# A change to a kernel

A Trainium2 kernel in raw Bass. Each change is traced through the code before it is run; then its result is given, and at the end why.

## The inputs

From the reference program:

~~~python
kernel_name = 'mk_seq_postln_d2_jaxref_r8_a2d4ea'
~~~

The reference program's inputs, by name, type and shape:

~~~text
L0_attn_x: float32 [8, 256, 256]
L0_attn_W_in: float32 [1024, 256]
L0_attn_conv_w: float32 [512, 1, 4]
L0_attn_conv_b: float32 [512]
L0_attn_W_out: float32 [256, 512]
L0_attn_W_mlp1: float32 [1024, 256]
L0_attn_W_mlp2: float32 [256, 1024]
L0_ffn_gate_w: float32 [32, 256]
L0_ffn_Wg: float32 [32, 256, 96]
L0_ffn_Wu: float32 [32, 256, 96]
L0_ffn_Wd: float32 [32, 96, 256]
L0_ffn_cWg: float32 [16, 256, 128]
L0_ffn_cWu: float32 [16, 256, 128]
L0_ffn_cWd: float32 [16, 128, 256]
L1_attn_Wq: float32 [256, 2048]
L1_attn_bq: float32 [2048]
L1_attn_Wk: float32 [256, 512]
L1_attn_bk: float32 [512]
L1_attn_Wv: float32 [256, 512]
L1_attn_bv: float32 [512]
L1_attn_Wo: float32 [2048, 256]
L1_attn_bo: float32 [256]
L1_ffn_gate_weight: float32 [16, 256]
L1_ffn_gate_up_weights: float32 [16, 352, 256]
L1_ffn_down_weights: float32 [16, 256, 176]
L1_ffn_shared_gate_up: float32 [704, 256]
L1_ffn_shared_down: float32 [256, 352]
~~~

## The kernel

This version passes the check below. Parts that the changes do not touch are left out, as marked.

~~~python
from contextlib import ExitStack
import numpy as np
import concourse.bass as bass
from concourse import mybir
ALU = mybir.AluOpType
ACT = mybir.ActivationFunctionType
AX_X = mybir.AxisListType.X
F32 = mybir.dt.float32
F32R = mybir.dt.float32r
BF16 = mybir.dt.bfloat16
U32 = mybir.dt.uint32
U16 = mybir.dt.uint16
P = 128
D = 256
DC = D // P
N_TOK = 8 * 256
SEQ = 256
BLK = 512
N_BLK = N_TOK // BLK
BPH = 2
N_HALF = N_BLK // BPH
TT = BLK // P
D_IN = 512
CT = D_IN // P
TAPS = 4
D_MLP = 4 * D
MT = D_MLP // P
# ... lines 28 to 43 left out
def build_program(nc, xT, w_mix, conv_wb, gw0, gw1, moe_w, sel, w_att, att_b, ident_d, outT):
    with ExitStack() as keep:
        stack = [keep]
        def sb(name, shape, dt=F32):
            return stack[-1].enter_context(nc.sbuf_tensor(name, shape, dt))
# ... lines 49 to 60 left out
        n_sqb = sb("n_sqb", [P, DC, BLK])
# ... lines 62 to 84 left out
        W_MIX = DC * 2 * D_IN + CT * D + DC * D_MLP + MT * D
# ... lines 86 to 88 left out
        with ExitStack() as phase:
# ... lines 90 to 92 left out
            hh = [sb(f"hh{i}", [P, DC, BLK], F32R) for i in range(2)]
            hl = [sb(f"hl{i}", [P, DC, BLK], F32R) for i in range(2)]
            yh = sb("yh", [P, CT, BLK], F32R)
# ... lines 96 to 98 left out
        with ExitStack() as tables:
            stack.append(tables)
            cws = sb("cws", [P, HT, NE])
            cpart.append(sb("cpart1", [P, HT, 3, NE], BF16))
            cwt.append(sb("cwt1", [3 * NE, N_HALF, BPH * BLK], BF16))
            with ExitStack() as phase:
                stack.append(phase)
                a_x = sb("a_x", [P, DC, BLK])
                xp = [sb(f"xp{i}", [P, 2, SEQ + TAPS - 1]) for i in range(2)]
                cacc = [sb(f"cacc{i}", [P, 2, SEQ]) for i in range(2)]
                sxc = sb("sxc", [P, BLK])
                sz = [sb(f"sz{i}", [P, BLK]) for i in range(2)]
                yt = sb("yt", [P, BLK])
                yl = sb("yl", [P, CT, BLK], F32R)
                rh = sb("rh", [P, NR, BLK], F32R)
                rl = sb("rl", [P, NR, BLK], F32R)
                a_xr = sb("a_xr", [P, DC, BLK])
                a_x1 = sb("a_x1", [P, DC, BLK])
                stack.pop()
            with ExitStack() as phase:
                stack.append(phase)
                wraw = [sb(f"wraw{i}", [P, WT]) for i in range(2)]
                whl = [(sb(f"wh{i}", [P, WT], F32R), sb(f"wl{i}", [P, WT], F32R)) for i in range(2)]
# ... lines 122 to 149 left out
        ps = keep.enter_context(nc.psum_tensor("ps", [P, 8, BLK], F32))
        STAT = 7
        def f32(ap):
            return ap.bitcast(F32)
# ... lines 154 to 162 left out
        axr_in = sem("axr_in")
# ... lines 164 to 170 left out
        r_hh = sem("r_hh")
        r_hl = sem("r_hl")
        l_r = sem("l_r")
# ... lines 174 to 180 left out
        z_mm = sem("z_mm")
# ... lines 182 to 188 left out
        mix_out = sem("mix_out")
        x1_done = sem("x1_done")
        x01_done = sem("x01_done")
        m1_mm = sem("m1_mm")
        m1_hi = sem("m1_hi")
        m1_lo = sem("m1_lo")
        m2_mm = sem("m2_mm")
# ... lines 196 to 199 left out
        g_lg = sem("g_lg")
# ... lines 201 to 205 left out
        w_in = [sem("w_in0"), sem("w_in1")]
# ... lines 207 to 239 left out
        t_lo = sem("t_lo")
        o_mm = sem("o_mm")
        o_hi = sem("o_hi")
        o_lo = sem("o_lo")
# ... lines 244 to 252 stand in the diff
        LN_OFF = rank[(LN, N_BLK)] - N_BLK
        def ln_rank(k):
            return rank[(LN, k)] if isinstance(k, int) else k + LN_OFF
        def r_of(k):
# ... lines 257 to 263 stand in the diff
        def att_norms(b):
            if isinstance(b, int) and b == 0:
                k = 2 * N_BLK - 2
                return {3: k, 8: k + 1}, {4: k, 11: k + 1}, {7: k, 12: k + 1}
# ... lines 268 to 278 left out
        o_in, o_out, o_m1 = 0, DC * 2 * D_IN, DC * 2 * D_IN + CT * D
# ... lines 280 to 286 left out
        def w_m1_t(c, j):
            return pair(mixh, mixl, o_m1 + c * D_MLP + j * P)
# ... lines 289 to 309 left out
        def product(out, terms, first=True, last=True):
            n = 0
            for (ah_, al_), (bh_, bl_) in terms:
                for a, b in ((ah_, bh_), (ah_, bl_), (al_, bh_)):
                    mm = nc.tensor.matmul(out, a, b, start=first and n == 0, stop=last and n == 3 * len(terms) - 1,
                                          skip_group_check=True)
                    n += 1
            return mm
# ... lines 318 to 321 left out
        def _(sp):
            def mix_load(c):
                if c >= 2:
                    sp.wait_ge(mix_lo, c - 1)
                sp.dma_start(ln_r[c % 2][:].rearrange("p a b -> p (a b)"), w_mix[:, c * RAWW:(c + 1) * RAWW]).then_inc(mix_in[c % 2], 16)
            def x_load(dst, b, done):
                sp.dma_start(dst[:], xT[:, :, b * BLK:(b + 1) * BLK]).then_inc(done, 16)
            x_load(a_x, 0, ax_in)
            mix_load(0)
            mix_load(1)
            sp.dma_start(ident[:], ident_d).then_inc(const_in, 16)
            sp.dma_start(convw[:], conv_wb).then_inc(const_in, 16)
            sp.dma_start(attb[:], att_b).then_inc(const_in, 16)
            sp.dma_start(gwr[:, 0], gw0).then_inc(const_in, 16)
            sp.dma_start(gwr[:, 1], gw1).then_inc(const_in, 16)
            mix_load(2)
            x_load(a_xr, 0, axr_in)
            sp.wait_ge(n_x, rank[(R1, 0)] + 1)
            x_load(a_x, 1, ax_in)
            for c in range(3, N_RAW_A):
                mix_load(c)
            for b in range(1, N_BLK):
# ... lines 344 to 351 stand in the diff
                sp.dma_start(raw[:], w_att[:, bass.ds(c * RAWW, RAWW)]).then_inc(att_in, 16)
            def tile_loads(g, t, s, first=False):
                if not first:
                    sp.wait_ge(w_lo, g - 1)
                sp.dma_start(wraw[s][:], moe_w[t]).then_inc(w_in[s], 16)
                if not first:
                    sp.wait_ge(e_c, BPH * (g - 1))
                sp.dma_start(selt[s][:].bitcast(U16), sel[t]).then_inc(sel_in[s], 16)
            sp.wait_ge(mix_out, N_BLK)
            for half in range(N_HALF):
                for s in range(2):
                    tile_loads(half * TILES_0 + s, s, s, first=half == 0)
                if half:
                    with sp.Fori(1, TILES_0 // 2) as i:
                        for s in range(2):
                            tile_loads(half * TILES_0 + 2 * i + s, sp.snap(2 * i + s), s)
# ... lines 368 to 371 left out
                sp.wait_ge(e_g, 1)
# ... lines 373 to 381 left out
            sp.wait_ge(e_dn, BPH * N_HALF * TILES_0)
            for b in range(N_BLK):
                if b:
                    sp.wait_ge(v_mm, b * VP)
                sp.wait_ge(l_xl, N_BLK + b + 1)
                sp.dma_start(f32(xbh[:]), f32(xh[:, :, b * BLK:(b + 1) * BLK])).then_inc(xb_in, 16)
                sp.dma_start(f32(xbl[:]), f32(xl[:, :, b * BLK:(b + 1) * BLK])).then_inc(xb_in, 16)
            sp.wait_ge(v_mm, N_BLK * VP)
            sp.wait_ge(s_mm, N_BLK * HEADS)
# ... lines 391 to 398 left out
            for b in range(N_BLK):
                sp.wait_ge(n_x, ln_rank(3 * N_BLK + b) + 1)
                sp.dma_start(outT[:, :, b * BLK:(b + 1) * BLK], r_of(3 * N_BLK + b)[:]).then_inc(store, 16)
            sp.wait_ge(store, 16 * N_BLK)
        @block.gpsimd
        def _(pool):
            def norm_sum(n):
                pool.wait_ge(n_sq, n + 1)
                nc.gpsimd.tensor_tensor(n_sumb[:], n_sqb[:, 0], n_sqb[:, 1], ALU.add).then_inc(n_sum, 1)
            def norm_pow(n):
                pool.wait_ge(n_in, n + 1)
                nc.gpsimd.tensor_tensor(n_powb[:], n_inb[:], half_c[:].broadcast_to([P, TT]), ALU.pow).then_inc(n_pow, 1)
            def norm(n):
                norm_sum(n)
                norm_pow(n)
            def ln_sum(k):
                pool.wait_ge(l_r, k + 1)
                pool.wait_ge(n_stat, ln_rank(k))
                nc.gpsimd.tensor_tensor(n_sumb[:], r_of(k)[:, 0], r_of(k)[:, 1], ALU.add).then_inc(l_sum, 1)
            def ln(k):
                ln_sum(k)
                norm(ln_rank(k))
            def y_low(b, ct):
                pool.wait_ge(y_hi, b * CT + ct + 1)
                if b >= 1:
                    pool.wait_ge(mix_out, b)
                nc.gpsimd.tensor_tensor(yl[:, ct], yt[:], f32(yh[:, ct]), ALU.subtract).then_inc(y_lo, 1)
            pool.wait_ge(const_ready, 7)
            norm(rank[(R1, 0)])
# ... lines 428 to 445 stand in the diff
                pool.wait_ge(w_in[s], 8 * (g - s) + 16)
                if not first:
                    pool.wait_ge(e_dn, BPH * (g - 1))
                pool_round(wh[s][:], wraw[s][:]).then_inc(w_hi, 1)
                pool.wait_ge(w_hi, g + 1)
                nc.gpsimd.tensor_tensor(wl[s][:], wraw[s][:], f32(wh[s][:]), ALU.subtract).then_inc(w_lo, 1)
            def att_split(c):
# ... lines 453 to 456 left out
                nc.gpsimd.tensor_tensor(attl[:, at], raw[:], f32(atth[:, at]), ALU.subtract).then_inc(att_lo, 1)
            def first_pairs(phase_d, half):
# ... lines 459 to 463 left out
                for i, k in enumerate(due_norms(phase_d, half)):
# ... lines 465 to 467 left out
                    norm_sum(ln_rank(k))
# ... lines 469 to 483 left out
            ln(2 * N_BLK - 2)
            with pool.Fori(0, N_BLK) as b:
                ln(2 * N_BLK - 1 + b)
# ... lines 487 to 493 left out
            for k in range(4 * N_BLK - BPH, 4 * N_BLK):
                ln(k)
        @block.scalar
        def _(act):
            def mix_split_hi(c):
                act.wait_ge(mix_in[c % 2], 16 * (c // 2 + 1))
                nc.scalar.copy(mixh[:, c * RAWW:(c + 1) * RAWW], ln_r[c % 2][:].rearrange("p a b -> p (a b)")).then_inc(mix_hi, 1)
            def norm_sq(n, x):
                if not isinstance(n, int) or n:
                    act.wait_ge(n_sum, n)
# ... lines 504 to 515 stand in the diff
                else:
                    act.wait_ge(x1_done, b + 1)
                n = rank[(i, b)]
                if n:
                    act.wait_ge(r_hl, r_rank[(i, b)])
                norm_sq(n, a_x if i == R1 else a_x1)
            def ln_sq(k):
                act.wait_ge(l_xc, k + 1)
                norm_sq(ln_rank(k), r_of(k))
            def ln_hi(k, b):
                act.wait_ge(n_x, ln_rank(k) + 1)
                nc.scalar.copy(xh[:, :, cols(b)], r_of(k)[:]).then_inc(l_xh, 1)
            def xp_out(b, ct):
                act.wait_ge(xp_mm, b * CT + ct + 1)
                nc.scalar.copy(xp[ct % 2][:, :, TAPS - 1:], ps[:, 4 + ct % 2].rearrange("p (a t) -> p a t", a=2)).then_inc(xp_ev, 1)
            def z_out(b, ct):
                act.wait_ge(z_mm, b * CT + ct + 1)
                nc.scalar.activation(sz[ct % 2][:], ps[:, 6], ACT.Silu).then_inc(z_ev, 1)
            def xc_act(b, ct):
                act.wait_ge(conv_tap, (b * CT + ct + 1) * TAPS)
                nc.scalar.activation(sxc[:], cacc[ct % 2][:].rearrange("p a t -> p (a t)"), ACT.Silu).then_inc(xc_silu, 1)
            def y_high(b, ct):
                act.wait_ge(y_prod, b * CT + ct + 1)
                if b >= 1:
                    act.wait_ge(mix_out, b)
                nc.scalar.copy(yh[:, ct], yt[:]).then_inc(y_hi, 1)
            def relu(b, j):
                act.wait_ge(m1_mm, b * MT + j + 1)
                if b or j >= NR:
                    act.wait_ge(m2_mm, b * MT + j - NR + 1)
                nc.scalar.activation(rh[:, j % NR], ps[:, 4 + j % 3], ACT.Relu).then_inc(m1_hi, 1)
            def routing_out(u, i):
                ne = E0 if u < N_HALF else E1
                act.wait_ge(g_mm, u * BPH + i + 1)
                nc.scalar.copy(lgt[0:ne, i], ps[0:ne, STAT]).then_inc(g_lt, 1)
            def routing_act(u):
                act.wait_ge(g_dif, u + 1)
                nc.scalar.activation(ex[:], ex[:], ACT.Exp).then_inc(g_exp, 1)
                if u < N_HALF:
                    nc.scalar.activation(sc[:], lg[:], ACT.Exp, scale=-1.0).then_inc(g_exp, 1)
            mix_split_hi(0)
            rms_sq(R1, 0)
            mix_split_hi(1)
            act.wait_ge(const_in, 5 * 16)
            nc.scalar.copy(gwh[:], gwr[:]).then_inc(const_ready, 1)
# ... lines 561 to 603 stand in the diff
                    y_high(0, 3)
                    mix_split_hi(5)
                    mix_split_hi(6)
# ... lines 607 to 613 stand in the diff
                            if j == 1:
# ... lines 615 to 622 stand in the diff
            def step_hi(n, q):
                act.wait_ge(e_t2, n + 1)
                nc.scalar.copy(ah[q][:], t2[q][:]).then_inc(e_ah, 1)
# ... lines 626 to 631 left out
            def sums_out(k0, done):
                act.wait_ge(e_dn, done)
                for q in range(BPH):
                    nc.scalar.copy(r_of(k0 + q)[:], ps[:, 2 * q:2 * q + 2]).then_inc(l_r, 1)
# ... lines 636 to 682 left out
            def head_t(b, h):
                act.wait_ge(t_mm, b * HEADS + h + 1)
                nc.scalar.copy(pth[:], ps[:, 4:6].rearrange("p a (k q) -> p a k q", k=2)).then_inc(t_hi, 1)
# ... lines 686 to 691 left out
            def value(b, g, h):
                act.wait_ge(v_mm, b * VP + g + 1)
                nc.scalar.copy(v_part(vh, g), ps[:, v_bank(b, g)].rearrange("p (t d) -> p t d", t=2)).then_inc(v_hi, 1)
            def att_sums(b):
# ... lines 696 to 698 left out
                ins.then_inc(l_r, 1)
# ... lines 700 to 721 left out
        def _(dve):
# ... lines 723 to 730 left out
            def mix_split_lo(c):
                dve.wait_ge(mix_hi, c + 1)
                o = c * RAWW
                nc.vector.tensor_tensor(mixl[:, o:o + RAWW], ln_r[c % 2][:].rearrange("p a b -> p (a b)"),
                                        f32(mixh[:, o:o + RAWW]), ALU.subtract).then_inc(mix_lo, 1)
            def norm_floor(n, layer):
                dve.wait_ge(n_stat, n + 1)
                if layer:
                    nc.vector.tensor_scalar(n_inb[:], ps[:, STAT, 0:TT], EPS, None, ALU.add).then_inc(n_in, 1)
                else:
                    nc.vector.tensor_scalar(n_inb[:], ps[:, STAT, 0:TT], TINY, None, ALU.max).then_inc(n_in, 1)
            def stat_bc():
                return ps[:, STAT:STAT + 1].broadcast_to([P, DC, BLK])
            def rms_mul(i, b):
                dve.wait_ge(n_bc, rank[(i, b)] + 1)
                x = a_x if i == R1 else a_x1
# ... lines 747 to 754 stand in the diff
            def ln_mul(k):
                dve.wait_ge(n_bc, ln_rank(k) + 1)
                nc.vector.tensor_tensor(r_of(k)[:], r_of(k)[:], stat_bc(), ALU.mult).then_inc(n_x, 1)
            def ln_lo(k, b):
                dve.wait_ge(l_xh, k + 1)
                nc.vector.tensor_tensor(xl[:, :, cols(b)], r_of(k)[:], f32(xh[:, :, cols(b)]), ALU.subtract).then_inc(l_xl, 1)
            def conv(b, ct):
                src, dst = xp[ct % 2], cacc[ct % 2]
                dve.wait_ge(xp_ev, b * CT + ct + 1)
                n = (b * CT + ct) * TAPS
                nc.vector.tensor_scalar(dst[:], src[:, :, TAPS - 1:], convw[:, ct, TAPS - 1:TAPS], convw[:, ct, TAPS:],
                                        ALU.mult, ALU.add).then_inc(conv_tap, 1)
                for k in range(1, TAPS):
                    w = TAPS - 1 - k
                    dve.wait_ge(conv_tap, n + k)
                    nc.vector.scalar_tensor_tensor(out=dst[:], in0=src[:, :, w:w + SEQ], scalar=convw[:, ct, w:w + 1],
                                                   in1=dst[:], op0=ALU.mult, op1=ALU.add).then_inc(conv_tap, 1)
            def prod(b, ct):
                dve.wait_ge(xc_silu, b * CT + ct + 1)
                if b or ct:
                    dve.wait_ge(y_lo, b * CT + ct)
                nc.vector.tensor_tensor(yt[:], sxc[:], sz[ct % 2][:], ALU.mult).then_inc(y_prod, 1)
            def relu_lo(b, j):
                dve.wait_ge(m1_hi, b * MT + j + 1)
                nc.vector.scalar_tensor_tensor(out=rl[:, j % NR], in0=ps[:, 4 + j % 3], scalar=0.0, in1=f32(rh[:, j % NR]),
                                               op0=ALU.max, op1=ALU.subtract).then_inc(m1_lo, 1)
            def advance(table, n=1000):
                for _ in range(n):
                    if next(table, None) is None:
                        return
# ... lines 785 to 787 left out
            def routing_dve(u):
# ... lines 789 to 796 left out
                nc.vector.tensor_copy(lg[:, :, 0:ne], ps[:, STAT, 0:HT * ne].rearrange("p (t e) -> p t e", t=HT)).then_inc(g_lg, 1)
# ... lines 798 to 801 left out
                dve.wait_ge(g_lg, u + 1)
# ... lines 803 to 805 left out
                nc.vector.tensor_tensor(ex[:], lg[:], bc(lmx[:]), ALU.subtract).then_inc(g_dif, 1)
# ... lines 807 to 872 left out
                for i, c in enumerate((cw, cws) if layer == 0 else (cw,)):
                    for part in range(3):
                        if part < 2:
# ... lines 876 to 878 left out
                            link(nc.vector.tensor_tensor(c[:], c[:], cpart[i][:, :, part], ALU.subtract))
# ... lines 880 to 888 left out
            norm_floor(rank[(R1, 0)], False)
            rms_mul(R1, 0)
            mix_split_lo(1)
            dve.wait_ge(const_ready, 7)
            nc.vector.tensor_tensor(gwl[:], gwr[:], f32(gwh[:]), ALU.subtract).then_inc(gwl_ready, 1)
# ... lines 894 to 952 stand in the diff
                                norm_floor(rank[(R1, b + 2)], False)
                            if j == 5:
# ... lines 955 to 965 stand in the diff
            def tile_dve(g, between=None, i0=0):
                for q in range(BPH):
                    n = BPH * g + q
# ... lines 969 to 975 left out
                    nc.vector.tensor_tensor(al[q][:], t2[q][:], f32(ah[q][:]), ALU.subtract).then_inc(e_al, 1)
                    if between:
                        between(i0 + q)
            def experts(phase_d, half):
                g0 = first_tile(phase_d, half)
                due = due_norms(phase_d, half)
                def between(i):
                    j, at = divmod(i - 2, 4)
                    if 0 <= j < len(due):
                        k = due[j]
                        if at == 0:
                            ln_center(k)
# ... lines 988 to 1000 left out
                table = routing_dve(2 * phase_d + 1) if half == 0 else None
# ... lines 1002 to 1023 left out
            def head_q(b, h):
                dve.wait_ge(q_hi, b * HEADS + h + 1)
                nc.vector.scalar_tensor_tensor(out=ql[h % 2][:], in0=ps[:, q_bank(b, h)], scalar=attb[:, h:h + 1], in1=f32(qh[h % 2][:]),
                                               op0=ALU.add, op1=ALU.subtract).then_inc(q_lo, 1)
# ... lines 1028 to 1037 left out
            def head_t(b, h):
                dve.wait_ge(t_hi, b * HEADS + h + 1)
                nc.vector.tensor_tensor(ptl[:].rearrange("p a k q -> p a (k q)"), ps[:, 4:6], f32(pth[:]).rearrange("p a k q -> p a (k q)"), ALU.subtract).then_inc(t_lo, 1)
            def head_o(b, h):
                dve.wait_ge(o_hi, b * HEADS + h + 1)
                nc.vector.scalar_tensor_tensor(out=ol[:], in0=ps[:, 7], scalar=attb[:, HEADS + KV + h // GRP:HEADS + KV + h // GRP + 1], in1=f32(oh[:]),
                                               op0=ALU.add, op1=ALU.subtract).then_inc(o_lo, 1)
            def kv_k(b, k):
                dve.wait_ge(k_hi, b * KV + k + 1)
                nc.vector.scalar_tensor_tensor(out=kl[k % 2][:], in0=ps[:, 6], scalar=attb[:, HEADS + k:HEADS + k + 1], in1=f32(kh[k % 2][:]),
                                               op0=ALU.add, op1=ALU.subtract).then_inc(k_lo, 1)
            def value(b, g, h):
                dve.wait_ge(v_hi, b * VP + g + 1)
                nc.vector.tensor_tensor(v_part(vl, g), ps[:, v_bank(b, g)].rearrange("p (t d) -> p t d", t=2),
                                        f32(v_part(vh, g)), ALU.subtract).then_inc(v_lo, 1)
            def attention(b, first=False, last=False):
                mean, var, factor = att_norms(b)
                table = routing_dve(2) if last else None
# ... lines 1056 to 1083 left out
        def _(pe):
            def norm_stat(n):
                pe.wait_ge(n_sum, n + 1)
                if not isinstance(n, int) or n:
                    pe.wait_ge(n_x, n)
                for t in range(TT):
                    mm = nc.tensor.matmul(ps[:, STAT, t:t + 1], n_sumb[:, t * P:(t + 1) * P], mean_w[:, 0:1], start=True, stop=True,
                                          skip_group_check=True)
                mm.then_inc(n_stat, 1)
            def norm_bc(n):
                pe.wait_ge(n_pow, n + 1)
                for t in range(TT):
                    mm = nc.tensor.matmul(ps[:, STAT, t * P:(t + 1) * P], n_powb[:, t:t + 1].broadcast_to([P, P]), ident[:],
                                          start=True, stop=True, skip_group_check=True)
                mm.then_inc(n_bc, 1)
            def ln_mean(k):
                pe.wait_ge(l_sum, k + 1)
                pe.wait_ge(n_x, ln_rank(k))
                nc.tensor.matmul(ps[:, STAT], mean_w[:], n_sumb[:], start=True, stop=True).then_inc(l_mean, 1)
            def project(b, ct, kind):
                bank = (4 + ct % 2) if kind == 0 else 6
                n = b * CT + ct
                if kind == 0 and n >= 2:
                    pe.wait_ge(xp_ev, n - 1)
                if kind == 1 and n >= 1:
                    pe.wait_ge(z_ev, n)
                if ct == 0 and b >= 2:
                    pe.wait_ge(m1_lo, (b - 1) * MT)
                product(ps[:, bank], [(w_in_t(c, kind * CT + ct), (hh[0][:, c], hl[0][:, c])) for c in range(DC)])\
                    .then_inc(z_mm if kind else xp_mm, 1)
            def mix_product(b, ct):
                pe.wait_ge(y_lo, b * CT + ct + 1)
                if b and ct == 0:
                    pe.wait_ge(x1_done, b)
                for m in range(DC):
                    mm = product(ps[:, m], [(w_out_t(ct, m), (yh[:, ct], yl[:, ct]))], first=ct == 0, last=ct == CT - 1)
                if ct == CT - 1:
                    mm.then_inc(mix_out, 1)
            def mlp_up(b, j):
                n = b * MT + j
                if n >= 3:
                    pe.wait_ge(m1_lo, n - 2 if j >= 3 else b * MT)
                if j < 2 and b + 1 < N_BLK:
# ... lines 1127 to 1133 stand in the diff
                    pe.wait_ge(l_r, b)
                for m in range(DC):
                    mm = product(ps[:, 2 + m], [(w_m2_t(j, m), (rh[:, j % NR], rl[:, j % NR]))], first=j == 0, last=j == MT - 1)
                mm.then_inc(m2_mm, 1)
            def routing_logits(u, i):
                layer, half = divmod(u, N_HALF)
                ne = E0 if layer == 0 else E1
                pe.wait_ge(gwl_ready, 1)
                pe.wait_ge(l_xl, 2 * layer * N_BLK + half * BPH + i + 1)
                if i:
                    pe.wait_ge(g_lt, u * BPH + i)
                else:
                    pe.wait_ge(n_x, ROUTE_AFTER[u])
                b = half * BPH + i
                product(ps[0:ne, STAT], [((gwh[:, layer, c, 0:ne], gwl[:, layer, c, 0:ne]),
                                          (xh[:, c, b * BLK:(b + 1) * BLK], xl[:, c, b * BLK:(b + 1) * BLK])) for c in range(DC)])\
                    .then_inc(g_mm, 1)
            def routing_columns(u):
                ne = E0 if u < N_HALF else E1
                pe.wait_ge(g_lt, (u + 1) * BPH)
                for t in range(HT):
                    mm = nc.tensor.transpose(ps[:, STAT, t * ne:(t + 1) * ne], lgt[0:ne, t // TT, (t % TT) * P:(t % TT + 1) * P], ident[0:ne, 0:ne])
                mm.then_inc(g_col, 1)
            pe.wait_ge(const_ready, 7)
            norm_stat(rank[(R1, 0)])
# ... lines 1159 to 1165 stand in the diff
                    mix_product(b, 0)
                    mix_product(b, 1)
                    if b >= 1:
# ... lines 1169 to 1204 stand in the diff
                    pe.wait_ge(r_hl, r_rank[(R2, b)] + 1)
                    for j in range(MT + 2):
                        if j < MT:
# ... lines 1208 to 1217 stand in the diff
                    pe.wait_ge(g_cwt, tr_count(u, i))
                for t in range(HT):
                    mm = nc.tensor.transpose(ps[0:3 * NE, STAT].bitcast(BF16)[:, t * P:(t + 1) * P],
                                             cpart[i][:, t].rearrange("p a e -> p (a e)"), ident_b[:])
# ... lines 1222 to 1227 left out
            def down(n, s, q):
                pe.wait_ge(e_al, n + 1)
                for m in range(DC):
                    o = 2 * D + m * P
                    mm = product(ps[:, 2 * q + m], [(pair(wh[s], wl[s], o), (ah[q][:], al[q][:]))], first=False, last=True)
                mm.then_inc(e_dn, 1)
            def tile_pe(g, s, half, table, first=False, before=None, after=None, i0=0):
                pe.wait_ge(w_lo, g + 1)
                for q in range(BPH):
# ... lines 1237 to 1253 left out
                    nc.tensor.matmul(ps[:, 6], selt[s][:], cwt[table][:, half, q * BLK:(q + 1) * BLK], start=True, stop=True).then_inc(e_c, 1)
            def experts(phase_d, half):
# ... lines 1256 to 1262 left out
                def after(i):
# ... lines 1264 to 1268 left out
                    if i == 1:
                        pe.wait_ge(l_r, k0)
# ... lines 1271 to 1431 left out
def att_schedule(b, first, last, k=None, v=None, q=None, s=None, mx=None, exp=None, norm=None, sums=None,
# ... lines 1433 to 1435 left out
    def do(step, h):
        if step and (h < HEADS or not last):
            step(*at(h))
# ... lines 1439 to 1447 left out
    if first:
        for h in range(-3, 0):
# ... lines 1450 to 1457 left out
            if h >= -2:
                do(s, h + 2)
                do(mx, h + 2)
            if h == -1 and v:
                v(b, 1, h)
    for h in range(HEADS):
# ... lines 1464 to 1472 left out
        else:
            do(q, h + 3)
        y_step(h)
        do(exp, h + 1)
        do(norm, h + 1)
        if sums and h == 0 and not first:
            sums(b - 1)
        if o:
# ... lines 1481 to 1493 stand in the diff
        if y:
            y(b, HEADS - 1)
        if sums:
# ... lines 1497 to 1571 left out
~~~

## The check

Each version is built for the chip and then run in the instruction-level simulator with its race detector on. The run must end, and the outputs must be finite and agree with the reference within bounds. A version can fail by a data race, a semaphore race, a deadlock, NaN or inf, wrong values, a read of memory that it has not written, or a refusal by the build. The simulator fills memory that was never written with NaN and refuses most reads of bytes that still belong to an earlier tile. The race detector takes semaphore waits and drains, with what follows from them, as order. Queue order serves between TensorE's matmuls and transposes, except in the row-tile case below; on another engine it does not order a compute instruction's write after an earlier compute instruction's read, whatever the distance. It also counts as data races, when nothing orders them, two engines on one PSUM bank and 32-partition quadrant, reads included; two matmuls from different row tiles of one tiling mode into one bank and quadrant; and two Pool instructions in which different Q7 cores both read or both write the same 16 partitions, the cores being counted from each operand's start partition. A wait on an engine's compute instruction covers its earlier compute instructions. Most reads of SBUF or PSUM bytes last written under another tensor's name are refused, padding included.

## Change 1, to the kernel above

~~~diff
--- before.py
+++ after.py
@@ -244,9 +244,10 @@
         y_mm = sem("y_mm")
         store = sem("store")
         R1, R2, LN = "first", "second", "layer"
+        LAST = N_BLK - 1
         order = [(R1, 0), (R1, 1)]
         for b in range(N_BLK):
-            order += [(LN, b - 1)] * (b >= 1) + [(R2, b)] + [(R1, b + 2)] * (b + 2 < N_BLK)
+            order += [(LN, b - 1)] * (b >= 1) + [(R2, b)] * (b < LAST) + [(R1, b + 2)] * (b + 2 < N_BLK) + [(R2, LAST)] * (b == LAST - 1)
         order += [(LN, k) for k in range(N_BLK - 1, 4 * N_BLK)]
         rank = {norm: n for n, norm in enumerate(order)}
         r_rank = {norm: n for n, norm in enumerate(x for x in order if x[0] != LN)}
@@ -257,7 +258,11 @@
             if not isinstance(k, int):
                 return ln_r[0]
             return ln_r[{2 * N_BLK - 2: 1, 2 * N_BLK - 1: 0}.get(k, 0 if 2 * N_BLK <= k < 3 * N_BLK else k % 2)]
-        ROUTE_AFTER = {0: ln_rank(N_BLK - 2) + 1, 1: ln_rank(N_BLK - 1) + 1, 2: ln_rank(3 * N_BLK - 3) + 1, 3: ln_rank(3 * N_BLK - 1) + 1}
+        ROUTE_AFTER = {0: rank[(R2, LAST - 1)] + 1, 1: ln_rank(N_BLK - 1) + 1, 2: ln_rank(3 * N_BLK - 3) + 1, 3: ln_rank(3 * N_BLK - 1) + 1}
+        def res(b):
+            return a_x if b == LAST else a_xr
+        def h_of(b):
+            return (hh[0], hl[0]) if b == LAST else (hh[1], hl[1])
         def due_norms(phase_d, half):
             k0 = (3 if phase_d else 1) * N_BLK
             return [k0, k0 + 1] if half else [k0 - 1]
@@ -344,8 +349,9 @@
                 if b + 1 < N_BLK:
                     sp.wait_ge(n_x, rank[(R1, b)] + 1)
                     x_load(a_x, b + 1, ax_in)
-                sp.wait_ge(l_r, b)
-                x_load(a_xr, b, axr_in)
+                if b < LAST:
+                    sp.wait_ge(l_r, b)
+                    x_load(a_xr, b, axr_in)
             def att_load(c):
                 if not isinstance(c, int):
                     sp.wait_ge(att_lo, c)
@@ -428,18 +434,21 @@
             norm(rank[(R1, 1)])
             for ct in range(CT):
                 y_low(0, ct)
-            for b in range(N_BLK):
+            def second(b):
+                pool.wait_ge(x1_done, b + 1)
+                norm_sum(rank[(R2, b)])
+                nc.gpsimd.tensor_tensor(res(b)[:], res(b)[:], a_x1[:], ALU.add).then_inc(x01_done, 1)
+                norm_pow(rank[(R2, b)])
+            for b in range(LAST):
                 if b >= 1:
                     ln(b - 1)
-                pool.wait_ge(x1_done, b + 1)
-                norm_sum(rank[(R2, b)])
-                nc.gpsimd.tensor_tensor(a_xr[:], a_xr[:], a_x1[:], ALU.add).then_inc(x01_done, 1)
-                norm_pow(rank[(R2, b)])
+                second(b)
                 for ct in range(CT):
-                    if b + 1 < N_BLK:
-                        y_low(b + 1, ct)
+                    y_low(b + 1, ct)
                 if b + 2 < N_BLK:
                     norm(rank[(R1, b + 2)])
+            second(LAST)
+            ln(LAST - 1)
             def pool_round(out, x):
                 return nc.gpsimd.tensor_tensor(out, x, one_c[:].broadcast_to(list(x.shape)), ALU.mult)
             def tile_split(g, s, first=False):
@@ -504,12 +513,13 @@
                 nc.scalar.activation(n_sqb[:], x[:], ACT.Square).then_inc(n_sq, 1)
             def rms_hi(i, b):
                 act.wait_ge(n_x, rank[(i, b)] + 1)
-                w = 0 if i == R1 else 1
                 if i == R1 and b >= 1:
                     act.wait_ge(z_mm, b * CT)
-                if i == R2 and b >= 1:
+                if i == R2 and b == LAST:
+                    act.wait_ge(z_mm, N_BLK * CT)
+                elif i == R2 and b >= 1:
                     act.wait_ge(m1_mm, b * MT)
-                nc.scalar.copy(hh[w][:], n_sqb[:]).then_inc(r_hh, 1)
+                nc.scalar.copy((hh[0] if i == R1 else h_of(b)[0])[:], n_sqb[:]).then_inc(r_hh, 1)
             def rms_sq(i, b):
                 if i == R1:
                     act.wait_ge(ax_in, 16 * (b + 1))
@@ -561,43 +571,36 @@
             nc.scalar.copy(ident_r[:], ident[:]).then_inc(const_ready, 1)
             nc.scalar.copy(ident_b[:], ident[:]).then_inc(const_ready, 1)
             rms_hi(R1, 0)
-            for b in range(-1, N_BLK):
+            for b in range(-1, N_BLK - 1):
                 if b >= 1:
                     ln_sq(b - 1)
                 if b >= 0:
                     rms_sq(R2, b)
-                nxt = b + 1 < N_BLK
                 if b < 0:
                     mix_split_hi(2)
                     rms_sq(R1, 1)
-                if nxt:
-                    xp_out(b + 1, 0)
-                    z_out(b + 1, 0)
+                xp_out(b + 1, 0)
+                z_out(b + 1, 0)
                 if b < 0:
                     mix_split_hi(3)
                 if b >= 1:
                     ln_hi(b - 1, b - 1)
-                if b == N_BLK - 1:
-                    for i in range(BPH):
-                        routing_out(0, i)
-                if nxt:
-                    xp_out(b + 1, 1)
-                    xc_act(b + 1, 0)
-                    z_out(b + 1, 1)
-                    y_high(b + 1, 0)
+                xp_out(b + 1, 1)
+                xc_act(b + 1, 0)
+                z_out(b + 1, 1)
+                y_high(b + 1, 0)
                 if b >= 0:
                     rms_hi(R2, b)
                 if b < 0:
                     mix_split_hi(4)
-                if nxt:
-                    xp_out(b + 1, 2)
-                    xc_act(b + 1, 1)
-                    z_out(b + 1, 2)
-                    y_high(b + 1, 1)
-                    xp_out(b + 1, 3)
-                    xc_act(b + 1, 2)
-                    z_out(b + 1, 3)
-                    y_high(b + 1, 2)
+                xp_out(b + 1, 2)
+                xc_act(b + 1, 1)
+                z_out(b + 1, 2)
+                y_high(b + 1, 1)
+                xp_out(b + 1, 3)
+                xc_act(b + 1, 2)
+                z_out(b + 1, 3)
+                y_high(b + 1, 2)
                 if b < 0:
                     rms_hi(R1, 1)
                     xc_act(0, 3)
@@ -607,7 +610,7 @@
                 else:
                     for j in range(MT):
                         relu(b, j)
-                        if j == 0 and nxt:
+                        if j == 0:
                             xc_act(b + 1, 3)
                             y_high(b + 1, 3)
                         if b + 2 < N_BLK:
@@ -615,8 +618,21 @@
                                 rms_sq(R1, b + 2)
                             if j == 5:
                                 rms_hi(R1, b + 2)
-                        if b == N_BLK - 1 and j == 1:
-                            routing_act(0)
+                        else:
+                            if j < BPH:
+                                routing_out(0, j)
+                            if j == 4:
+                                rms_sq(R2, LAST)
+                            if j == 5:
+                                routing_act(0)
+                            if j == 7:
+                                rms_hi(R2, LAST)
+            for j in range(MT):
+                relu(LAST, j)
+                if j == 2:
+                    ln_sq(LAST - 1)
+                if j == 6:
+                    ln_hi(LAST - 1, LAST - 1)
             def step_silu(n, q):
                 act.wait_ge(e_g, n + 1)
                 nc.scalar.activation(sg[q][:], ps[:, 4], ACT.Silu).then_inc(e_sg, 1)
@@ -747,8 +763,8 @@
                 nc.vector.tensor_tensor(n_sqb[:], x[:], stat_bc(), ALU.mult).then_inc(n_x, 1)
             def rms_lo(i, b):
                 dve.wait_ge(r_hh, r_rank[(i, b)] + 1)
-                w = 0 if i == R1 else 1
-                nc.vector.tensor_tensor(hl[w][:], n_sqb[:], f32(hh[w][:]), ALU.subtract).then_inc(r_hl, 1)
+                high, low = (hh[0], hl[0]) if i == R1 else h_of(b)
+                nc.vector.tensor_tensor(low[:], n_sqb[:], f32(high[:]), ALU.subtract).then_inc(r_hl, 1)
             def ln_center(k):
                 dve.wait_ge(l_mean, k + 1)
                 nc.vector.tensor_tensor(r_of(k)[:], r_of(k)[:], stat_bc(), ALU.subtract).then_inc(l_xc, 1)
@@ -894,59 +910,58 @@
             rms_lo(R1, 0)
             mix_split_lo(2)
             dve.wait_ge(pad_zero, 2)
-            for b in range(-1, N_BLK):
-                nxt = b + 1 < N_BLK
+            def mlp_sum(b):
+                dve.wait_ge(m2_mm, (b + 1) * MT)
+                dve.wait_ge(x01_done, b + 1)
+                nc.vector.tensor_tensor(r_of(b)[:], ps[:, 2:4], res(b)[:], ALU.add).then_inc(l_r, 1)
+            def mixer_sum(b):
+                dve.wait_ge(mix_out, b + 1)
+                if b < LAST:
+                    dve.wait_ge(axr_in, 16 * (b + 1))
+                nc.vector.tensor_tensor(a_x1[:], ps[:, 0:2], res(b)[:], ALU.add).then_inc(x1_done, 1)
+            for b in range(-1, LAST):
                 if b >= 1:
-                    dve.wait_ge(m2_mm, b * MT)
-                    dve.wait_ge(x01_done, b)
-                    nc.vector.tensor_tensor(r_of(b - 1)[:], ps[:, 2:4], a_xr[:], ALU.add).then_inc(l_r, 1)
+                    mlp_sum(b - 1)
                     ln_center(b - 1)
                 if b >= 0:
-                    dve.wait_ge(mix_out, b + 1)
-                    dve.wait_ge(axr_in, 16 * (b + 1))
-                    nc.vector.tensor_tensor(a_x1[:], ps[:, 0:2], a_xr[:], ALU.add).then_inc(x1_done, 1)
+                    mixer_sum(b)
                 if b >= 1:
                     norm_floor(ln_rank(b - 1), True)
-                if nxt:
-                    conv(b + 1, 0)
+                conv(b + 1, 0)
                 if b >= 1:
                     ln_mul(b - 1)
-                if b == N_BLK - 1:
-                    table = routing_dve(0)
-                    advance(table, 1)
                 if b >= 0:
                     norm_floor(rank[(R2, b)], False)
                 if b < 0:
                     norm_floor(rank[(R1, 1)], False)
                     mix_split_lo(3)
-                if nxt:
-                    conv(b + 1, 1)
+                conv(b + 1, 1)
                 if b >= 0:
                     rms_mul(R2, b)
                 else:
                     rms_mul(R1, 1)
-                if nxt:
-                    prod(b + 1, 0)
+                prod(b + 1, 0)
                 if b >= 1:
                     ln_lo(b - 1, b - 1)
                 if b >= 0:
                     rms_lo(R2, b)
                 if b < 0:
                     mix_split_lo(4)
-                if nxt:
-                    conv(b + 1, 2)
-                    prod(b + 1, 1)
-                    conv(b + 1, 3)
-                    prod(b + 1, 2)
+                conv(b + 1, 2)
+                prod(b + 1, 1)
+                conv(b + 1, 3)
+                prod(b + 1, 2)
                 if b < 0:
                     rms_lo(R1, 1)
                     prod(0, 3)
                     mix_split_lo(5)
                     mix_split_lo(6)
                 else:
+                    if b == LAST - 1:
+                        table = routing_dve(0)
                     for j in range(MT):
                         relu_lo(b, j)
-                        if j == 0 and nxt:
+                        if j == 0:
                             prod(b + 1, 3)
                         if b + 2 < N_BLK:
                             if j == 3:
@@ -955,11 +970,32 @@
                                 rms_mul(R1, b + 2)
                             if j == 6:
                                 rms_lo(R1, b + 2)
-                        if b == N_BLK - 1:
-                            advance(table, 2 if j < 2 else 7)
-            dve.wait_ge(m2_mm, N_BLK * MT)
-            dve.wait_ge(x01_done, N_BLK)
-            nc.vector.tensor_tensor(r_of(N_BLK - 1)[:], ps[:, 2:4], a_xr[:], ALU.add).then_inc(l_r, 1)
+                        else:
+                            if j == 2:
+                                advance(table, 1)
+                            if j == 3:
+                                mixer_sum(LAST)
+                            if j == 4:
+                                advance(table, 2)
+                            if j == 5:
+                                norm_floor(rank[(R2, LAST)], False)
+                            if j == 6:
+                                rms_mul(R2, LAST)
+                            if j == 7:
+                                rms_lo(R2, LAST)
+            mlp_sum(LAST - 1)
+            for j in range(MT):
+                relu_lo(LAST, j)
+                if j == 1:
+                    ln_center(LAST - 1)
+                if j == 3:
+                    norm_floor(ln_rank(LAST - 1), True)
+                if j == 5:
+                    ln_mul(LAST - 1)
+                if j == 6:
+                    ln_lo(LAST - 1, LAST - 1)
+                advance(table, 5 if j < 5 else 3)
+            mlp_sum(LAST)
             advance(table)
             for i in range(2):
                 routing_table(0, i)
@@ -1127,7 +1163,7 @@
                     pe.wait_ge(xp_ev, (b + 2) * CT - 1 + j)
                 if j == 2 and b + 1 < N_BLK:
                     pe.wait_ge(z_ev, (b + 2) * CT)
-                product(ps[:, 4 + j % 3], [(w_m1_t(c, j), (hh[1][:, c], hl[1][:, c])) for c in range(DC)]).then_inc(m1_mm, 1)
+                product(ps[:, 4 + j % 3], [(w_m1_t(c, j), (h_of(b)[0][:, c], h_of(b)[1][:, c])) for c in range(DC)]).then_inc(m1_mm, 1)
             def mlp_down(b, j):
                 pe.wait_ge(m1_lo, b * MT + j + 1)
                 if b and j == 0:
@@ -1159,7 +1195,7 @@
             norm_bc(rank[(R1, 0)])
             pe.wait_ge(mix_lo, 2)
             pe.wait_ge(r_hl, 1)
-            for b in range(-1, N_BLK):
+            for b in range(-1, LAST):
                 if b >= 0:
                     if b == 0:
                         pe.wait_ge(mix_lo, 3)
@@ -1169,36 +1205,21 @@
                         ln_mean(b - 1)
                     mix_product(b, 2)
                     mix_product(b, 3)
-                    if b + 1 < N_BLK:
-                        pe.wait_ge(r_hl, r_rank[(R1, b + 1)] + 1)
-                nxt = b + 1 < N_BLK
-                if nxt:
-                    project(b + 1, 0, 0)
+                    pe.wait_ge(r_hl, r_rank[(R1, b + 1)] + 1)
+                project(b + 1, 0, 0)
                 if b >= 1:
                     norm_stat(ln_rank(b - 1))
-                if nxt:
-                    project(b + 1, 0, 1)
+                project(b + 1, 0, 1)
                 if b >= 1:
                     norm_bc(ln_rank(b - 1))
-                if nxt:
-                    project(b + 1, 1, 0)
-                if b == N_BLK - 1:
-                    for i in range(BPH):
-                        routing_logits(0, i)
-                    routing_columns(0)
+                project(b + 1, 1, 0)
                 n = rank[(R2, b)] if b >= 0 else rank[(R1, 1)]
-                if b < N_BLK - 1:
-                    norm_stat(n)
-                if nxt:
-                    project(b + 1, 1, 1)
-                if b == N_BLK - 1:
-                    pe.wait_ge(g_lg, 1)
-                    norm_stat(n)
+                norm_stat(n)
+                project(b + 1, 1, 1)
                 norm_bc(n)
-                if nxt:
-                    for ct in range(2, CT):
-                        project(b + 1, ct, 0)
-                        project(b + 1, ct, 1)
+                for ct in range(2, CT):
+                    project(b + 1, ct, 0)
+                    project(b + 1, ct, 1)
                 if b >= 0:
                     if b == 0:
                         pe.wait_ge(mix_lo, N_RAW_A)
@@ -1208,10 +1229,36 @@
                             mlp_up(b, j)
                         if j >= 2:
                             mlp_down(b, j - 2)
-                        if b + 2 < N_BLK and j == 3:
-                            norm_stat(rank[(R1, b + 2)])
-                        if b + 2 < N_BLK and j == 5:
-                            norm_bc(rank[(R1, b + 2)])
+                        if b + 2 < N_BLK:
+                            if j == 3:
+                                norm_stat(rank[(R1, b + 2)])
+                            if j == 5:
+                                norm_bc(rank[(R1, b + 2)])
+                        else:
+                            if j < BPH:
+                                routing_logits(0, j)
+                            if j == 2:
+                                routing_columns(0)
+                            if j in (2, 3):
+                                for ct in range(2):
+                                    mix_product(LAST, 2 * (j - 2) + ct)
+                            if j == 5:
+                                pe.wait_ge(g_lg, 1)
+                                norm_stat(rank[(R2, LAST)])
+                            if j == 7:
+                                norm_bc(rank[(R2, LAST)])
+            pe.wait_ge(r_hl, r_rank[(R2, LAST)] + 1)
+            for j in range(MT + 2):
+                if j < MT:
+                    mlp_up(LAST, j)
+                if j >= 2:
+                    mlp_down(LAST, j - 2)
+                if j == 1:
+                    ln_mean(LAST - 1)
+                if j == 3:
+                    norm_stat(ln_rank(LAST - 1))
+                if j == 5:
+                    norm_bc(ln_rank(LAST - 1))
             def routing_transposes(u, i):
                 pe.wait_ge(g_part, tr_count(u, i) + 1)
                 if i:
@@ -1481,13 +1528,13 @@
             o(b, h)
         if new_k:
             do(q, h + 3)
-        do(s, h + 2)
-        do(mx, h + 2)
         if v and h % GRP == 2:
             if h < 8:
                 v(b, 2 + h // GRP, h)
             elif not last:
                 v(b + 1, h // GRP - 2, h)
+        do(s, h + 2)
+        do(mx, h + 2)
         if end:
             end(h)
     if last:
~~~

### Trace

1. The hunks in order, with N_BLK = 4 and LAST = 3.
- `order`: (R2, 3) moves before (LN, 2). `ROUTE_AFTER[0]` changes, and `res` and `h_of` are new: the residual of block 3 is `a_x`, and its R2 split is in `hh[0]`/`hl[0]`.
- SP: no `a_xr` load for block 3.
- Pool: `second(b)` adds into `res(b)`; `second(3)` comes before `ln(2)`.
- ACT `rms_hi` picks `h_of`. The ACT loop stops at b = 2, routing and R2(3) move inside the relu loop of b = 2, and there is a separate relu loop for block 3.
- DVE: `rms_lo`, `mixer_sum`, `mlp_sum`, and the same restructuring (banks 0-3, `a_x1`).
- PE: `mlp_up` operands; routing and `mix_product(3, ..)` go into the MLP loop of b = 2; tail loop for block 3 (bank 7 STAT, banks 0-1).
- `att_schedule`: `v` moves before `s` and `mx`.

2. Ranks. The order is R1(0)=0, R1(1)=1, R2(0)=2, R1(2)=3, LN0=4, R2(1)=5, R1(3)=6, LN1=7, R2(2)=8, R2(3)=9, LN2=10, LN3=11, LN4=12. LN_OFF = 12 - 4 = 8, as before. r_rank of R2(2) is 6 and of R2(3) is 7. ROUTE_AFTER[0] = 9, which `n_x` reaches after `rms_mul(R2, 2)`. Every engine follows 8, 9, 10: Pool runs `second(2)`, `second(3)`, `ln(2)`; ACT squares R2(2), R2(3), LN2; DVE and PE agree. This closes.

3. Does the new interleaving deadlock in b = 2? PE at j = 0 issues `mlp_up(2,0)` and logits 0. At j = 1, logits 1 need `g_lt` >= 1, which ACT gives with `routing_out(0,0)` after `relu(2,0)`. At j = 2, `routing_columns` needs `g_lt` 2, after `relu(2,1)`, whose matmul is already issued. `mix_product(3,0..1)` needs `y_lo` 13 and 14, and `mix_product(3,2..3)` at j = 3 needs 15 and 16. `prod(3,3)` and `y_high(3,3)` are issued at j = 0, so they come. DVE at j = 3 waits in `mixer_sum(3)` for mix_out >= 4, after `relu_lo(2,3)`; PE at j = 3 needs only `m1_lo` for (2,1). No cycle is seen.

4. Bank 7. Logits wait n_x >= 9, columns wait g_lt >= 2, DVE copies `lg` at j = 2, and PE waits `g_lg` 1 before `norm_stat(9)`. `ln_mean(2)` waits n_x >= 10, and `norm_stat(10)` waits `l_xc` through `n_sum`. This closes.

5. `n_sqb` and the R2(3) split. `rms_sq(R2,3)` waits x1_done 4, r_hl >= 7 and n_sum >= 9, so the Pool and DVE readers are finished. `rms_hi(R2,3)` waits z_mm >= 16, so the projections have finished reading `hh[0]` and `hl[0]`. `ln_sq(2)` waits `l_xc` 3, which DVE raises after `rms_lo(R2,3)`. This closes.

6. `a_x1`. `mixer_sum(3)` overwrites what Pool read in `second(2)`. It waits mix_out 4, which PE raises after `y_lo` 16, and Pool's `y_low(3, ..)` follows `second(2)`. A wait on an engine's compute instruction covers its earlier compute instructions, so this closes. `mlp_sum(2)` reads `a_xr` after x01_done 3, and no later `x_load` writes `a_xr`, so this closes too.

7. `a_x` as a residual. Who writes it before the first moved read? The load of block 3, with ax_in at 64. ACT waits for that in `rms_sq(R1,3)`, and DVE's `rms_mul(R1,3)` follows through n_bc. `mixer_sum(3)` comes later on DVE, so the data is there. Who writes those bytes next? `a_x = sb("a_x", [P, DC, BLK])` is the first tensor of its `phase` stack, 2*512*4 = 4096 bytes per partition. That stack closes, and the next phase opens at the same base with `wraw = [sb(f"wraw{i}", [P, WT]) ...]`. WT is not printed, but `down` reads from column 2*D + m*P with width P, so WT is at least 768, or 3072 bytes. `wraw0` then takes bytes 0 to 3071 or more of that base and `wraw1` follows from 3072 or later. `wraw0` lies on `a_x` whatever WT is.

8. What holds back the first write of `wraw0`? SP runs `sp.wait_ge(mix_out, N_BLK)` and then `tile_loads(0, 0, 0, first=True)`. With `first` true there is no wait on `w_lo`, so `sp.dma_start(wraw[s][:], moe_w[t])` starts at mix_out = 4. Earlier SP waits reach only l_r >= 2 and n_x >= rank(R1,2)+1 = 4. No diff hunk changes this wait.

9. Before the change mix_out 4 was enough: the last read of `a_x` was `rms_mul(R1, 3)`, ahead of the block 3 projections and thus of mix_out 4. The tensors still live after it, `rh`, `rl`, `a_xr` and `a_x1`, sit behind a_x 4096 + xp 4144 + cacc 4096 + sxc 2048 + sz 4096 + yt 2048 + yl 8192 = 28720 bytes, while six tiles at WT = 768 take 18432.

10. After the change, DVE waits `mix_out` >= 4 in `mixer_sum(3)` and then reads `res(3)` = `a_x`. The DMA into `wraw0` waits for the same value of the same semaphore. Neither waits for the other. Pool then reads and writes `a_x` in `second(3)` after x1_done 4, and `mlp_sum(3)` reads it after m2_mm 32. SP waits on neither x1_done, x01_done nor l_r 4 before the loads. Could SP be late by construction? It arrives at the wait once l_r >= 2 and the earlier loads are issued, well before mix_out 4. The race therefore holds on every schedule.

11. Remaining place: in `att_schedule` the engines that call it share the changed order of `v` and `s`/`mx`. Some of the bodies and `v_bank` are left out, so nothing is decided there, and it runs later anyway.

12. Ranking. The certain fault is the expert-tile DMA writing `wraw0` over the live `a_x`, unordered with DVE's read and with Pool's read and write. Without the race detector, a refused read under another name, or wrong values in block 3, would follow from the same overlap if the DMA's bytes were there when `a_x` is read. The first unordered pair appears around mix_out 4, where DVE's read needs no DMA latency. The forecast is a data race.

Verdict before the run: it fails with a data race (chance of passing: 4 in 100).

### Result

The version failed with a data race.

~~~text
RaceCondition: Single-core race (core 0)
READ(a_x) without proper synchronization with prior op WRITE(wraw0) that updates w_in0 to 16, but this READ only waited on w_in0 >= 0. The prior op is SDMA packets on HWDGE queue of SP (qSPDynamicHW) engines 0,1,2,3,4,5,6,7,8,9,10,11,12,13,14,15 (#19 on engine 0).
Prior Instruction I-82 :  SP DMACopy wait:S[mix_out]>=4 out=[dt.float32@wraw0_set:[[768, 128], [1, 768]]] in=[dt.float32@in_moe_w_set:[[768, 128], [1, 768]]] queue=qSPDynamicHW mode=Copy oob_is_err=True cce_op=AluOpType.bypass single_packet=False ant_dge_precooked=True  update:S[w_in0]+=16
Current Instruction I-2977 : DVE TensorTensor wait:S[mix_out]>=4 out=[dt.float32@a_x1_set:[[1024, 128], [1, 1024]]] in=[dt.float32@ps_set:[[4096, 128], [1, 1024]], dt.float32@a_x_set:[[1024, 128], [1, 1024]]] op=AluOpType.add  update:S[x1_done]++1
~~~

## Trying a fix

Steps 7 to 10 found it: the message's `wraw0` DMA and DVE add into `a_x1` both wait only `mix_out` >= 4, while the add reads `a_x`. SP must wait for the last such reader, `mlp_sum(3)`, hence `l_r` 4; this also guards `wraw1`.

~~~diff
--- before.py
+++ after.py
@@ -364,5 +364,5 @@
                     sp.wait_ge(e_c, BPH * (g - 1))
                 sp.dma_start(selt[s][:].bitcast(U16), sel[t]).then_inc(sel_in[s], 16)
-            sp.wait_ge(mix_out, N_BLK)
+            sp.wait_ge(l_r, N_BLK)
             for half in range(N_HALF):
                 for s in range(2):
~~~

`l_r` 4 follows `mixer_sum(3)`, Pool's add through `x01_done` 4, and the last read of `a_x`. Nothing before `mlp_sum(3)` needs an expert tile, so no cycle appears, and `l_r` 5 comes only after the loads. What remains is hidden behind the first fault: left-out tensors that may share bytes with the longer-lived `hh[0]` and `hl[0]`, and the new order of `v` in `att_schedule`. A pass is more likely than not. Chance of passing: 77 in 100.

The patched version passed the check.

The pass confirms that `l_r` 4 orders the expert loads after every use of `a_x`, so the patch cures the fault; the patched version was not run on a chip. It gives up letting the first two `wraw` loads, and the `selt` loads behind them, overlap block 3's MLP. Allocating `a_x` away from the tiles would also remove the overlap. The pass does not prove the reordered `v` in `att_schedule` by itself.

## Why change 1 failed

The deciding rule comes from the check: between SP's DMA and DVE, only semaphore waits and drains, with what follows from them, order accesses. Before the change the last read of `a_x` was `rms_mul(R1, 3)`, which precedes block 3's projections. A chip would be harmed too (not run): nothing protects the bytes, and `mlp_sum(3)`, held until m2_mm 32, would likely add expert weights to block 3.

The trace in hindsight. The forecast was right. Steps 7 to 10 decided it.

Step 8 is false in "reach only l_r >= 2 and n_x >= rank(R1,2)+1 = 4": `mix_load` also waits for `mix_lo`, up to 5 for c = 6. All of that is earlier than mix_out 4, so the finding stands.

Step 3 is false in "needs only `m1_lo` for (2,1)": as the same step says just before, `mix_product(3, 3)` also needs y_lo 16, which `prod(3, 3)` at j = 0 feeds.

The result settles WT = 768 and that `wraw0` overlaps `a_x`, which step 7 inferred. The patched version's pass supports the conclusions of steps 2 to 6. The check found no fault in the `att_schedule` change, which step 11 left open over left-out bodies.

To carry over. When a change keeps an SBUF tensor in use longer, find every tensor that later takes any of its bytes, and check that the first write of each is ordered after all uses of the old tensor, reads and writes, the new last one included.
